# A change to a kernel

A Trainium2 kernel in raw Bass. Each change is traced through the code before it is run; then its result is given, and at the end why.

## The inputs

The reference program's inputs, by name, type and shape:

~~~text
x: float32 [8, 512, 288]
cond_1152: float32 [8, 288]
L0_cond_P: float32 [288, 64]
L0_cond_W: float32 [2016, 288]
L0_cond_b: float32 [2016]
L1_cond_w_adaln: float32 [288, 1728]
L1_cond_b_adaln: float32 [1728]
L1_cond_w_qkv: float32 [288, 864]
L1_cond_b_qkv: float32 [864]
L1_cond_w_proj: float32 [288, 288]
L1_cond_b_proj: float32 [288]
L1_cond_w_gate: float32 [288, 4]
L1_cond_w1: float32 [4, 288, 1152]
L1_cond_b1: float32 [4, 1152]
L1_cond_w2: float32 [4, 1152, 288]
L1_cond_b2: float32 [4, 288]
~~~

## The kernel

This version passes the check below. Parts that the changes do not touch are left out, as marked.

~~~python
from contextlib import ExitStack
import concourse.bass as bass
from concourse import mybir
F32 = mybir.dt.float32
F32R = mybir.dt.float32r
BF16 = mybir.dt.bfloat16
ALU = mybir.AluOpType
ACT = mybir.ActivationFunctionType
AX = mybir.AxisListType
NB, T, C = 8, 512, 288
NT = T // 128
D = 64
CH = 96
NCH = C // CH
NH = 16
HD = C // NH
HP = 7
MT = 5
MROWS = [HP * HD] * 4 + [2 * C - 4 * HP * HD]
NPAIR = 6
KROWS = NPAIR * HD
NPART = 3
SCALE = HD ** -0.5
NE = 4
HID = 1152
HT = HID // 128
STACK = 96
XW = 256 + STACK
VW = 20
NSQ = 16
NG = NE * NB
# ... lines 32 to 34 left out
UP_DONE, DIAG_DONE = range(1, 3)
def vf_step(piece):
    return 3 + piece * 2 // 3
MODS_AT = tuple(range(19, 31))
GATES_AT = (60, 62)
SQ0 = 31
TAYLOR = [1.0]
for _k in range(1, 12):
    TAYLOR.append(TAYLOR[-1] / _k)
def build(nc, x, condT, P, WT, bU, w_adaln, b_adaln, w_qkv, b_qkv, w_proj, b_proj, w_gate, w1, b1T, w2, b2, out):
    up_d = nc.dram_tensor("up_scratch", (NB, D, D), F32).ap()
    gate_d = nc.dram_tensor("gate_scratch", (NB, 2, C), F32).ap()
    rot_d = nc.dram_tensor("rot_scratch", (NB, D, C), F32).ap()
    mod_d = nc.dram_tensor("mod_scratch", (NB, 128, 12), F32).ap()
    qk_d = nc.dram_tensor("qk_scratch", (2 * NH, NPART, HD, T), BF16).ap()
    xn_d = nc.dram_tensor("xn_scratch", (NB, 128, 5, T), F32).ap()
    with ExitStack() as ctx:
        def sb(name, shape, dt=F32, c=ctx):
            return c.enter_context(nc.sbuf_tensor(name, shape, dt))
        def sem(name):
            return ctx.enter_context(nc.semaphore(name))
        R = [ctx.enter_context(nc.psum_tensor(f"ringR{k}", [128, 512], F32)) for k in range(2)]
        ST = [ctx.enter_context(nc.psum_tensor(f"ringS{k}", [128, 2, 512], F32)) for k in range(2)]
        OB = [ctx.enter_context(nc.psum_tensor(f"bankO{k}", [128, 512], F32)) for k in range(2)]
# ... lines 59 to 72 left out
        wql = sb("wql", [128, 2, 3 * C], F32R, ab)
        bqk = sb("bqk", [128, MT], F32, ab)
        bv = sb("bv", [128, C], F32, ab)
        U = sb("U", [CH, NCH, D], F32, ab)
# ... lines 77 to 79 left out
        A = sb("A", [CH, NCH, D], F32, a)
        V0 = sb("V0", [CH, D], F32, a)
        a0m = sb("a0m", [CH, 2], F32, a)
        maskge = sb("maskge", [CH, D], F32, a)
        striu = sb("striu", [D, D], F32, a)
        Es = sb("Es", [CH, D], F32, a)
        sc = sb("sc", [CH, 16], F32, a)
        t1 = sb("t1", [CH, D], F32, a)
        cc = sb("cc", [CH, D], F32, a)
        VT = sb("VT", [D, C], F32, a)
        XX = sb("XX", [D, 2, D], F32, a)
        Y = sb("Y", [D, D], F32, a)
        UT = sb("UT", [D, C], F32, a)
        dd = sb("dd", [D, 4], F32, a)
        sT = sb("sT", [CH, NCH, NB], F32, a)
        cT = sb("cT", [CH, NCH, NB], F32, a)
        eT = sb("eT", [CH, NCH, NB], F32, a)
        wad = sb("wad", [CH, NCH, 6 * C], F32, a)
        wad2 = sb("wad2", [CH, NCH, 4, STACK], F32, a)
        bad = sb("bad", [1, 6 * C], F32, a)
        bad2 = sb("bad2", [1, 4, STACK], F32, a)
        modt = sb("modt", [128, NB, 12], F32, a)
        gts = sb("gts", [NB, 2, C], F32, a)
        wts = sb("wts", [CH, 4, NCH, 512], F32, a)
        vf = sb("vf", [NB, D * D], F32, a)
        bUs = sb("bUs", [D, D], F32, a)
        Ab = sb("Ab", [D, NB, D], F32, a)
        A2 = sb("A2", [D, NB, D], F32, a)
        A3 = sb("A3", [D, NB, D], F32, a)
        A4 = sb("A4", [D, NB, D], F32, a)
        Bk = sb("Bk", [D, NB, D], F32, a)
        RR = sb("RR", [D, NB, D], F32, a)
        RT = sb("RT", [D, NB, D], F32, a)
        L = sb("L", [D, NB, D], F32, a)
        rs = sb("rs", [D, NB], F32, a)
        nrm = sb("nrm", [NB, 2], F32, a)
        pw = sb("pw", [NB, 2, NSQ], F32, a)
        fs = sb("fs", [NB, NSQ + 1], F32, a)
        fq = sb("fq", [NB, NSQ], F32, a)
        dg = sb("dg", [NB, NB, NSQ + 1], F32, a)
        fsb = sb("fsb", [D, NB, NSQ + 1], F32, a)
        Gs = sb("Gs", [D, NB, C], F32, a)
        a.close()
        Qs = sb("Qs", [128, NH, T], BF16, ab)
        Ks = sb("Ks", [128, NH, T], BF16, ab)
        PT = sb("PT", [128, 2, NT, T], F32, ab)
        Va = sb("Va", [128, NT, NH, VW], F32, ab)
        xin = sb("xin", [128, NT, C], F32, ab)
        xT = sb("xT", [CH, NCH, T], F32, ab)
        zT = sb("zT", [D, T], F32, ab)
        oTh = sb("oTh", [VW, T], F32, ab)
        st6 = sb("st6", [128, 2, NT, 6], F32, ab)
        mv = sb("mv", [128, 2, NT, 2], F32, ab)
        ve = sb("ve", [128, 2, NT], F32, ab)
        rstd = sb("rstd", [128, 2, NT], F32, ab)
        xh = sb("xh", [128, NT, XW], F32, ab)
        F = sb("F", [128, 3, T], F32, ab)
        prt = sb("prt", [128, 2, NPART, T], BF16, ab)
        Hh = sb("Hh", [128, 3, T], F32R, ab)
        Hl = sb("Hl", [128, 2, T], F32R, ab)
        Nh = sb("Nh", [128, 3, T], F32R, ab)
        Nl = sb("Nl", [128, 2, T], F32R, ab)
        QF = sb("QF", [128, 2, T], F32, ab)
        mx = sb("mx", [128, NT, NH // NT, NT], F32, ab)
        mr = sb("mr", [128, 16], F32, ab)
        mp = sb("mp", [128, NPART, 16], BF16, ab)
        mTs = sb("mTs", [48, 2, 128], BF16, ab)
        rec = sb("rec", [128, 2, NT, 2], F32, ab)
        o = sb("o", [128, NT, C], F32, ab)
        gat = sb("gat", [128, 2, C], F32, ab)
        rot = sb("rot", [D, C], F32, ab)
        modf = sb("modf", [128, 12], F32, ab)
        modn = sb("modn", [128, 12], F32, ab)
        yt = sb("yt", [128, 2, C], F32, ab)
        lg = sb("lg", [128, NT, NE], F32, ab)
        k1 = sb("k1", [128, NT, NE], F32, ab)
        k2 = sb("k2", [128, NT, NE], F32, ab)
        us = sb("us", [128, NT, NE], F32, ab)
        l2 = sb("l2", [128, NT, NE], F32, ab)
        m12 = sb("m12", [128, 4, NT], F32, ab)
        ab.close()
        et = sb("et", [128, 4, C])
        gc = sb("gc", [128, 2, C])
        wr = sb("wr", [128, HT, 3, 128], F32)
        vr = sb("vr", [128, HT, C], F32)
        w1h = sb("w1h", [128, HT, 3, 128], F32R)
        w1l = sb("w1l", [128, HT, 2, 128], F32R)
        w2h = sb("w2h", [128, HT, C], F32R)
        w2l = sb("w2l", [128, HT, C], F32R)
        b1s = sb("b1s", [128, NE * HT])
        xn = sb("xn", [128, 2, 5, T], F32R)
        GF = sb("GF", [128, 3, T])
        Gh = sb("Gh", [128, 3, T], F32R)
        Gl = sb("Gl", [128, 3, T], F32R)
        names = """const ld_P ld_cond ld_wad ld_misc ld_wq ld_bU
 e_silu s_silu p_mods mods p_gates gates mod_out gate_out p_vf vf_ready vf_out up_in expm_pool expm_ps expm_dve expm_act
 p_sq sq_ready rotm p_rot rot_ready rot_out
 qrE qrD sigma upd a0 V_ready XT_ready p_Y Y_ready p_X p_U U_ready
 wq_split dch pch
 kones vones ld_x ld_rot ld_modf ld_modn ld_gat
 xT_ps xT_sb z_ps z_sb delta_ps xrot bst mvf var_eps rstd_f xh_f1 hT_ps hF hHi hLo
 qk_ps qkF qkh qkr qkm qkl v_ps v_sb s_ps smax mparts mT_ps mT_sb st_ps expd av_ps avT tok_ps orec o_sb oT_ps oT_sb proj_ps yg x2_1
 bst2 mvn var_eps2 rstd_n xh_n nT_ps nF nHi nLo xn_out
 gl_ps lgc top g_exp cw_ready cwT_ps cwT_sb b2_ps b2g x2_2
 ld_b1 w_free w_hi w_lo m1_ps gelu ghi glo m2_ps eg acc apart""".split()
        S = {n: sem(n) for n in names}
        qin = [sem(f"qk_in_quad{k}") for k in range(4)]
        wraw = [sem(f"w_raw{t}") for t in range(HT)]
        ld_wt = [sem(f"ld_wt{k}") for k in range(4)]
        parts_out = [sem(f"parts_out{k}") for k in range(2)]
        m_in = [sem(f"max_in{k}") for k in range(2)]
        ld_xn = [sem(f"ld_xn{k}") for k in range(2)]
        ld_gc = [sem(f"ld_gc{k}") for k in range(2)]
        yout = sem("y_stored")
        block = ctx.enter_context(nc.Block())
        def fixed(i, n):
            return isinstance(i, int) and i == n
        def parts_stored(i, m):
            return (i * (3 - m % 2) + (m // 2 + 1)) * NPART * 16
        tok = OB[1][:, 0:NT * 2 * VW].rearrange("p (t s d) -> p t s d", t=NT, s=2)
        def m1_bank(t):
            return (ST[0][:, 0, :], ST[0][:, 1, :], ST[1][:, 0, :])[t % 3]
        def m2_bank(t):
            return (R[0][:], R[1][:], OB[0][:], OB[1][:])[t]
        def behind(i, h, n, first):
            return (i, h - n) if h >= n else None if first else (i - 1, h - n + NH)
        def quad_before(i, h):
            return (i, h // 4 - 1) if h else (i - 1, 3)
        XT_AT, Z_AT, DELTA_AT, NORM_AT, HT_AT, HLO_AT = 1, 3, 5, 6, 7, 10
        QK_AT = {10: (0,), 11: (1,), 12: (2,), 13: (3, 4)}
        V_AT = 9
        OT_AT, NORM2_AT = 11, 15
        PROJ_AT = {12: (0, 1), 14: (2, 3)}
        NT_AT, GATE_AT, CW_AT, B2_AT = 2, 4, 7, 8
        def wait_apart(engine, sem, value):
            engine.wait_ge(sem, value)
            engine.sem_inc(S["apart"], 1)
        def bc(ap, shape):
            return ap.to_broadcast(shape)
        @block.sync
        def _(sp):
            sp.dma_start(A[:], P.rearrange("(t p) d -> p t d", p=CH)).then_inc(S["ld_P"], 16)
            sp.dma_start(cT[:], condT.rearrange("(t p) b -> p t b", p=CH)).then_inc(S["ld_cond"], 16)
            def load_wt(n):
                sp.dma_start(wts[:, n % 4], WT[:, n * 512:(n + 1) * 512].rearrange("(t p) n -> p t n", p=CH))\
                    .then_inc(ld_wt[n % 4], 16)
            for n in range(4):
                load_wt(n)
            sp.dma_start(bUs[:], bU).then_inc(S["ld_bU"], 16)
            for n in range(4, 8):
                sp.wait_ge(S["p_vf"], n - 3)
                load_wt(n)
            sp.dma_start(wad[:], w_adaln.rearrange("(t p) n -> p t n", p=CH)).then_inc(S["ld_wad"], 16)
            sp.dma_start(bad[:], b_adaln.rearrange("(o n) -> o n", o=1)).then_inc(S["ld_wad"], 16)
            for k, s in enumerate((0, 1, 3, 4)):
                for r in range(3):
                    sp.dma_start(wad2[:, :, k, 32 * r:32 * r + 32],
                                 w_adaln[:, s * C + 256:(s + 1) * C].rearrange("(t p) n -> p t n", p=CH)).then_inc(S["ld_wad"], 16)
                    sp.dma_start(bad2[:, k, 32 * r:32 * r + 32],
                                 b_adaln[s * C + 256:(s + 1) * C].rearrange("(o n) -> o n", o=1)).then_inc(S["ld_wad"], 16)
            sp.wait_ge(S["vf_ready"], 8)
            sp.dma_start(up_d.rearrange("b i j -> b (i j)"), vf[:]).then_inc(S["vf_out"], 16)
            sp.wait_ge(S["vf_out"], 16)
            sp.dma_start(Ab[:], up_d.rearrange("b i j -> i b j")).then_inc(S["up_in"], 16)
            sp.dma_start(wqr[:, 0:2, :], w_qkv[0:256, :].rearrange("(t p) n -> p t n", p=128)).then_inc(S["ld_wq"], 16)
            sp.dma_start(wgr[:, 0:2, :], w_gate[0:256, :].rearrange("(t p) n -> p t n", p=128)).then_inc(S["ld_wq"], 16)
            for r in range(3):
                sp.dma_start(wqr[32 * r:32 * r + 32, 2, :], w_qkv[256:C, :]).then_inc(S["ld_wq"], 16)
                sp.dma_start(wgr[32 * r:32 * r + 32, 2, :], w_gate[256:C, :]).then_inc(S["ld_wq"], 16)
            sp.dma_start(wp[:], w_proj.rearrange("(t p) n -> p t n", p=CH)).then_inc(S["ld_misc"], 16)
            sp.dma_start(b2s[:], b2).then_inc(S["ld_misc"], 16)
            for m in range(MT):
                sp.dma_start(bqk[0:MROWS[m], m:m + 1],
                             b_qkv[m * HP * HD:m * HP * HD + MROWS[m]].rearrange("(p o) -> p o", o=1)).then_inc(S["ld_misc"], 16)
            sp.dma_start(bv[:], b_qkv[2 * C:3 * C].partition_broadcast(128)).then_inc(S["ld_misc"], 16)
            sp.dma_start(bp[:], b_proj.partition_broadcast(128)).then_inc(S["ld_misc"], 16)
            sp.wait_ge(S["mods"], 8)
            sp.dma_start(mod_d.rearrange("b p k -> p b k"), modt[:]).then_inc(S["mod_out"], 16)
            sp.wait_ge(S["gates"], 2)
            sp.dma_start(gate_d, gts[:]).then_inc(S["gate_out"], 16)
            sp.wait_ge(S["rot_ready"], 8)
            sp.dma_start(rot_d.rearrange("b d n -> d b n"), Gs[:]).then_inc(S["rot_out"], 16)
            sp.wait_ge(S["rot_out"], 16)
            sp.wait_ge(S["mod_out"], 16)
            sp.wait_ge(S["gate_out"], 16)
            sp.wait_ge(S["wq_split"], 5)
            def load_front(i):
                if not (isinstance(i, int) and i == 0):
                    wait_apart(sp, S["xrot"], i * NT)
                    sp.wait_ge(S["xT_ps"], i * 3)
                    sp.wait_ge(S["delta_ps"], i * NT)
                    wait_apart(sp, S["hF"], i * 3)
                sp.dma_start(xin[:], x[i].rearrange("(t p) c -> p t c", p=128)).then_inc(S["ld_x"], 16)
                sp.dma_start(rot[:], rot_d[i]).then_inc(S["ld_rot"], 16)
                sp.dma_start(modf[:], mod_d[i]).then_inc(S["ld_modf"], 16)
            def load_tail(i):
                if not (isinstance(i, int) and i == 0):
                    wait_apart(sp, S["nF"], i * 3)
                    wait_apart(sp, S["b2g"], i * NT)
                sp.dma_start(modn[:], mod_d[i]).then_inc(S["ld_modn"], 16)
                sp.dma_start(gat[:], gate_d[i].partition_broadcast(128)).then_inc(S["ld_gat"], 16)
            def store_parts(i):
                for m in range(MT):
                    wait_apart(sp, S["qkl"], i * MT + m + 1)
                    n = MROWS[m] // HD
                    for p in range(NPART):
                        sp.dma_start(qk_d[m * HP:m * HP + n, p], prt[0:MROWS[m], m % 2, p, :]).then_inc(parts_out[m % 2], 16)
            def load_quad(i, q):
                if q == 0:
                    sp.wait_ge(parts_out[0], parts_stored(i, 4))
                    wait_apart(sp, parts_out[1], parts_stored(i, 3))
                if not (isinstance(i, int) and i == 0):
                    wait_apart(sp, S["st_ps"], (i - 1) * 32 + 8 * q + 8)
                h = 4 * q
                for stack, base, groups in ((Ks, NH, ((0, 3, 0), (3, 2, 0), (5, 1, 0))), (Qs, 0, None)):
                    if groups:
                        for g, n, p in groups:
                            src = qk_d[base + h:base + h + 4, p:p + n].rearrange("h p d t -> (p d) h t")
                            sp.dma_start(stack[g * HD:(g + n) * HD, h:h + 4, :], src).then_inc(qin[q], 16)
                    else:
                        for g, p in enumerate((0, 0, 0, 1, 1, 2)):
                            src = qk_d[base + h:base + h + 4, p].rearrange("h d t -> d h t")
                            sp.dma_start(stack[g * HD:(g + 1) * HD, h:h + 4, :], src).then_inc(qin[q], 16)
            def load_max(i, q):
                wait_apart(sp, S["mT_sb"], i * 4 + q + 1)
                sp.dma_start(Qs[KROWS:KROWS + NPART, 4 * q:4 * q + 4, :], mTs[:, q % 2, :]).then_inc(m_in[q % 2], 16)
            def store_xn(i):
                sp.wait_ge(S["nHi"], i * 4 + 4)
                wait_apart(sp, S["nLo"], i * 2 + 2)
                sp.dma_start(xn_d[i, :, 0:2, :], Nh[:, 0:2, :].bitcast(F32)).then_inc(S["xn_out"], 16)
                sp.dma_start(xn_d[i, :, 2:4, :], Nl[:].bitcast(F32)).then_inc(S["xn_out"], 16)
                sp.dma_start(xn_d[i, 0:STACK, 4, :], Nh[0:STACK, 2, :].bitcast(F32)).then_inc(S["xn_out"], 16)
            load_front(0)
            store_parts(0)
            for q in range(4):
                load_quad(0, q)
            def sequence(i, first=False, second=False, last=False):
                early = not (first or second)
                if not last:
                    load_front(i + 1)
                if not first:
                    load_max(i - 1, 3)
                    load_quad(i, 2)
                load_max(i, 0)
                if early:
                    store_xn(i - 2)
                if not first:
                    load_quad(i, 3)
                    load_tail(i - 1)
                load_max(i, 1)
                load_max(i, 2)
                if not last:
                    store_parts(i + 1)
                    load_quad(i + 1, 0)
                    load_quad(i + 1, 1)
            def load_expert(e):
                for t in range(HT):
                    if not (isinstance(e, int) and e == 0):
                        wait_apart(sp, S["w_hi"], e * HT * 2)
                        wait_apart(sp, S["w_lo"], e * HT * 3)
                    cols = slice(t * 128, (t + 1) * 128)
                    sp.dma_start(wr[:, t, 0:2, :], w1[e, 0:256, cols].rearrange("(c p) n -> p c n", p=128)).then_inc(wraw[t], 16)
                    for r in range(3):
                        sp.dma_start(wr[32 * r:32 * r + 32, t, 2, :], w1[e, 256:C, cols]).then_inc(wraw[t], 16)
                    sp.dma_start(vr[:, t, :], w2[e, cols, :]).then_inc(wraw[t], 16)
            sequence(0, first=True)
            sequence(1, second=True)
            with sp.Fori(2, NB - 1) as i:
                sequence(i)
            sequence(NB - 1, last=True)
            load_max(NB - 1, 3)
            store_xn(NB - 2)
            load_tail(NB - 1)
            sp.wait_ge(S["st_ps"], NB * 32)
            sp.wait_ge(S["av_ps"], NB * 32)
            sp.wait_ge(S["v_sb"], NB * NT)
            load_expert(0)
            store_xn(NB - 1)
            sp.wait_ge(S["xn_out"], NB * 48)
            sp.wait_ge(S["x2_2"], NB * NT)
            sp.dma_start(b1s[:], b1T).then_inc(S["ld_b1"], 16)
            def group_loads(e, pair, u, peeled=False):
                b = pair * 2 + u
                if not peeled:
                    g1 = e * NB + pair * 2 + (u - 1)
                    wait_apart(sp, S["m1_ps"], g1 * HT)
                    wait_apart(sp, S["eg"], g1 * NT)
                sp.dma_start(xn[:, u, 0:4, :].bitcast(F32), xn_d[b, :, 0:4, :]).then_inc(ld_xn[u], 16)
                sp.dma_start(xn[0:STACK, u, 4, :].bitcast(F32), xn_d[b, 0:STACK, 4, :]).then_inc(ld_xn[u], 16)
                sp.dma_start(gc[:, u, :], gate_d[b, 1, :].partition_broadcast(128)).then_inc(ld_gc[u], 16)
            group_loads(0, 0, 0, peeled=True)
            group_loads(0, 0, 1, peeled=True)
            load_expert(1)
            with sp.Fori(1, NB // 2) as p:
                for u in range(2):
                    group_loads(0, p, u)
            with sp.Fori(1, NE - 1) as e:
                with sp.Fori(0, NB // 2) as p:
                    for u in range(2):
                        group_loads(e, p, u)
                load_expert(e + 1)
            with sp.Fori(0, NB // 2) as p:
                for u in range(2):
                    group_loads(NE - 1, p, u)
            with sp.Fori(0, NB) as b:
                wait_apart(sp, S["acc"], ((NE - 1) * NB) * NT + (b + 1) * NT)
                sp.dma_start(out[b].rearrange("(t p) c -> p t c", p=128), X2[:, b]).then_inc(yout, 16)
            sp.wait_ge(yout, NB * 16)
        @block.gpsimd
        def _(pool):
            chain = [0]
            def link(ins):
                chain[0] += 1
                ins.then_inc(S["pch"], 1)
                pool.wait_ge(S["pch"], chain[0])
            link(pool.memset(ident[:], 0.0))
            link(pool.affine_select(out=ident[:], in_=ident[:], compare_op=ALU.not_equal, fill=1.0, base=0,
                                    pattern=[[-1, 128]], channel_multiplier=1))
            link(pool.tensor_copy(identb[:], ident[:]))
            link(pool.memset(ones[:], 1.0))
            link(pool.memset(nhalf[:], -0.5))
            link(pool.memset(modt[:], 0.0))
            link(pool.memset(maskge[:], 1.0))
            link(pool.affine_select(out=maskge[:], in_=maskge[:], compare_op=ALU.is_ge, fill=0.0, base=0,
                                    pattern=[[-1, D]], channel_multiplier=1))
            link(pool.memset(striu[:], 1.0))
            link(pool.affine_select(out=striu[:], in_=striu[:], compare_op=ALU.is_gt, fill=0.0, base=0,
                                    pattern=[[1, D]], channel_multiplier=-1))
            for t in range(NSQ):
                pool.memset(pw[:, 0, t:t + 1], 2.0 ** t).then_inc(S["pch"], 1)
                pool.memset(pw[:, 1, t:t + 1], 2.0 ** -(t + 1)).then_inc(S["pch"], 1)
            chain[0] += 2 * NSQ
            pool.wait_ge(S["pch"], chain[0])
            pool.memset(sc[:, 15:16], 0.0).then_inc(S["const"], 1)
            pool.wait_ge(S["s_silu"], 2)
            pool.tensor_tensor(sT[:], cT[:], eT[:], ALU.mult).then_inc(S["s_silu"], 1)
            pool.wait_ge(S["up_in"], 16)
            pool.wait_ge(S["ld_bU"], 16)
            pool.tensor_tensor(Ab[:], Ab[:], bc(bUs[:].unsqueeze(1), [D, NB, D]), ALU.add).then_inc(S["expm_pool"], 1)
            pool.wait_ge(S["expm_dve"], FLAGS_DONE)
            pool.tensor_tensor(dg[:], bc(ident[0:NB, 0:NB].unsqueeze(2), [NB, NB, NSQ + 1]),
                               bc(fs[:].unsqueeze(1), [NB, NB, NSQ + 1]), ALU.mult).then_inc(S["expm_pool"], 1)
            pool.wait_ge(S["ld_wq"], 128)
            pool.tensor_copy(wqh[:, 0:2, :], wqr[:, 0:2, :]).then_inc(S["wq_split"], 1)
            pool.tensor_copy(wqh[0:STACK, 2, :], wqr[0:STACK, 2, :]).then_inc(S["wq_split"], 1)
            pool.tensor_copy(wgh[:, 0:2, :], wgr[:, 0:2, :]).then_inc(S["wq_split"], 1)
            pool.tensor_copy(wgh[0:STACK, 2, :], wgr[0:STACK, 2, :]).then_inc(S["wq_split"], 1)
            pool.wait_ge(S["wq_split"], 4)
            link(pool.tensor_tensor(wql[:], wqr[:, 0:2, :], wqh[:, 0:2, :].bitcast(F32), ALU.subtract))
            link(pool.tensor_tensor(wgl[:], wgr[:, 0:2, :], wgh[:, 0:2, :].bitcast(F32), ALU.subtract))
            link(pool.tensor_tensor(wqh[64:96, 2, :], wqr[64:96, 2, :], wqh[64:96, 2, :].bitcast(F32), ALU.subtract))
            pool.tensor_tensor(wgh[64:96, 2, :], wgr[64:96, 2, :], wgh[64:96, 2, :].bitcast(F32), ALU.subtract)\
                .then_inc(S["wq_split"], 1)
            pool.wait_ge(S["sq_ready"], 2 * NSQ)
            pool.tensor_tensor(RT[:], RT[:], bc(ident[0:D, 0:D].unsqueeze(1), [D, NB, D]), ALU.subtract).then_inc(S["rotm"], 1)
            pool.wait_ge(S["rot_out"], 16)
            pool.wait_ge(S["mod_out"], 16)
            pool.wait_ge(S["gate_out"], 16)
            pool.wait_ge(S["p_rot"], NB)
            pool.memset(Ks[96:128], 1.0).then_inc(S["kones"], 1)
            pool.wait_ge(S["kones"], 1)
            pool.memset(Va[:, :, :, HD:HD + 1], 1.0).then_inc(S["vones"], 1)
            pool.wait_ge(S["vones"], 1)
            pool.memset(Va[:, :, :, HD + 1:VW], 0.0).then_inc(S["vones"], 1)
            def eps_pow(i, k, mean_sem, out_sem, chain_sem):
                wait_apart(pool, mean_sem, i * NT + NT)
                pool.tensor_scalar(ve[:, k], mv[:, k, :, 1], 1.0, 1e-6, ALU.mult, ALU.add).then_inc(chain_sem, 1)
                wait_apart(pool, chain_sem, i + 1)
                pool.tensor_tensor(rstd[:, k], ve[:, k], nhalf[:], ALU.pow).then_inc(out_sem, 1)
            def split_front(i):
                for c in range(3):
                    rows = 128 if c < 2 else STACK
                    wait_apart(pool, S["hF"], i * 3 + c + 1)
                    if c == 0 and not fixed(i, 0):
                        wait_apart(pool, S["v_ps"], i * NT)
                    pool.tensor_copy(Hh[0:rows, c, :], F[0:rows, c, :]).then_inc(S["hHi"], 1)
                pool.wait_ge(S["hHi"], i * 4 + 3)
                pool.tensor_tensor(Hh[32:64, 2, :], F[32:64, 2, :], Hh[32:64, 2, :].bitcast(F32), ALU.subtract)\
                    .then_inc(S["hHi"], 1)
                pool.wait_ge(S["hHi"], i * 4 + 4)
            def last_parts(i, tiles=range(MT)):
                for m in tiles:
                    pool.wait_ge(S["qkm"], i * MT + m + 1)
                    pool.tensor_tensor(prt[0:MROWS[m], m % 2, 2, :], QF[0:MROWS[m], m % 2, :],
                                       prt[0:MROWS[m], m % 2, 1, :], ALU.subtract).then_inc(S["qkl"], 1)
            def split_expert(e, tiles=range(HT)):
                for t in tiles:
                    wait_apart(pool, wraw[t], e * 80 + 80)
                    if not (isinstance(e, int) and e == 0):
                        wait_apart(pool, S["m2_ps"], (e * NB - 1) * HT + (t + 1))
                    pool.tensor_copy(w1h[:, t, 0:2, :], wr[:, t, 0:2, :]).then_inc(S["w_hi"], 1)
                    pool.tensor_copy(w1h[0:STACK, t, 2, :], wr[0:STACK, t, 2, :]).then_inc(S["w_free"], 1)
                    pool.tensor_copy(w2h[:, t, :], vr[:, t, :]).then_inc(S["w_hi"], 1)
                    pool.wait_ge(S["w_hi"], e * (2 * HT) + (2 * t + 2))
                    pool.wait_ge(S["w_free"], e * HT + (t + 1))
                    pool.tensor_tensor(w1l[:, t], wr[:, t, 0:2, :], w1h[:, t, 0:2, :].bitcast(F32), ALU.subtract)\
                        .then_inc(S["w_lo"], 1)
                    pool.wait_ge(S["w_lo"], e * (3 * HT) + (3 * t + 1))
                    pool.tensor_tensor(w1h[64:96, t, 2, :], wr[64:96, t, 2, :], w1h[64:96, t, 2, :].bitcast(F32),
                                       ALU.subtract).then_inc(S["w_lo"], 1)
                    pool.wait_ge(S["w_lo"], e * (3 * HT) + (3 * t + 2))
                    pool.tensor_tensor(w2l[:, t, :], vr[:, t, :], w2h[:, t, :].bitcast(F32), ALU.subtract)\
                        .then_inc(S["w_lo"], 1)
            def split_tail(i):
                for c in range(3):
                    rows = 128 if c < 2 else STACK
                    wait_apart(pool, S["nF"], i * 3 + c + 1)
                    if c == 0 and not fixed(i, 0):
                        pool.wait_ge(S["xn_out"], i * 48)
                        wait_apart(pool, S["gl_ps"], i)
                    pool.tensor_copy(Nh[0:rows, c, :], F[0:rows, c, :]).then_inc(S["nHi"], 1)
                pool.wait_ge(S["nHi"], i * 4 + 3)
                pool.tensor_tensor(Nh[32:64, 2, :], F[32:64, 2, :], Nh[32:64, 2, :].bitcast(F32), ALU.subtract)\
                    .then_inc(S["nHi"], 1)
                pool.wait_ge(S["nHi"], i * 4 + 4)
            def sequence(i, first=False, second=False, last=False):
                for h in range(NH):
                    if h == NT_AT and not (first or second):
                        split_tail(i - 2)
                    if h == NORM_AT and not last:
                        eps_pow(i + 1, 0, S["mvf"], S["rstd_f"], S["var_eps"])
                    if h == HT_AT and not last:
                        split_front(i + 1)
                    if h in QK_AT and not last:
                        last_parts(i + 1, QK_AT[h])
                    if h == NORM2_AT and not first:
                        eps_pow(i - 1, 1, S["mvn"], S["rstd_n"], S["var_eps2"])
            eps_pow(0, 0, S["mvf"], S["rstd_f"], S["var_eps"])
            split_front(0)
            last_parts(0)
            sequence(0, first=True)
            sequence(1, second=True)
            with pool.Fori(2, NB - 1) as i:
                sequence(i)
            sequence(NB - 1, last=True)
            split_tail(NB - 2)
            split_expert(0, range(0, 3))
            eps_pow(NB - 1, 1, S["mvn"], S["rstd_n"], S["var_eps2"])
            split_tail(NB - 1)
            split_expert(0, range(3, HT))
            with pool.Fori(1, NE) as e:
                split_expert(e)
        @block.scalar
        def _(act):
            act.wait_ge(S["ld_cond"], 16)
            act.activation(eT[:], cT[:], ACT.Exp, scale=-1.0).then_inc(S["e_silu"], 1)
            def side(k):
                for n in range(8):
                    if k == vf_step(3 * n + 2):
                        act.wait_ge(S["p_vf"], n + 1)
                        act.activation(vf[:, n * 512:(n + 1) * 512], bank[2 + n % 2][0:NB, :], ACT.Copy).then_inc(S["vf_ready"], 1)
                if k == MODS_AT[-1]:
                    act.wait_ge(S["p_mods"], 1)
# ... lines 533 to 580 left out
            act.wait_ge(S["rot_out"], 16)
            act.wait_ge(S["ld_misc"], 16 * (4 + MT))
            act.wait_ge(S["wq_split"], 5)
            def xT_out(i):
                for c in range(NCH):
                    act.wait_ge(S["xT_ps"], i * 3 + c + 1)
                    act.activation(xT[:, c, :], R[c % 2][0:CH, :], ACT.Copy).then_inc(S["xT_sb"], 1)
            def z_out(i):
                act.wait_ge(S["z_ps"], i + 1)
                act.activation(zT[:], R[1][0:D, :], ACT.Copy).then_inc(S["z_sb"], 1)
            def hT_out(i, nosplit=False):
                act.wait_ge(S["ld_modf"], i * 16 + 16)
                for c in range(3):
                    rows = 128 if c < 2 else STACK
                    act.wait_ge(S["hT_ps"], i * 3 + c + 1)
                    if c == 0 and not fixed(i, 0):
                        act.wait_ge(S["hHi"], i * 4)
                        act.wait_ge(S["hLo"], i * 2)
                        if not fixed(i, 1):
                            act.wait_ge(S["nHi"], (i - 2) * 4)
                            act.wait_ge(S["nLo"], (i - 2) * 2)
                    act.activation(F[0:rows, c, :], R[c % 2][0:rows, :], ACT.Identity, scale=modf[0:rows, 3 + c:4 + c],
                                   bias=modf[0:rows, c:c + 1]).then_inc(S["hF"], 1)
            def qk_out(i, tiles=range(MT)):
                for m in tiles:
                    rows = MROWS[m]
                    act.wait_ge(S["qk_ps"], i * MT + m + 1)
                    if m >= 2:
                        act.wait_ge(S["qkl"], i * MT + (m - 1))
                        act.wait_ge(parts_out[m % 2], parts_stored(i, m - 2))
                    elif not fixed(i, 0):
                        act.wait_ge(S["qkl"], i * MT)
                        act.wait_ge(parts_out[m % 2], parts_stored(i - 1, 4 - m % 2))
                    src = R[(m + 1) % 2][0:rows, :]
# ... lines 615 to 617 left out
            def mT_out(i, q):
                act.wait_ge(S["mT_ps"], i * 4 + q + 1)
                if q >= 2 or not fixed(i, 0):
                    act.wait_ge(m_in[q % 2], (i * 2 + q // 2) * 16)
                act.activation(mTs[:, q % 2, :], R[0][0:48, 0:64].bitcast(BF16), ACT.Copy).then_inc(S["mT_sb"], 1)
            def exps(i, h, k):
                act.wait_ge(S["st_ps"], i * 32 + (2 * h + k + 1))
                if h >= 2 or not fixed(i, 0):
                    act.wait_ge(S["av_ps"], i * 32 + (2 * (h - 2) + k + 1))
                act.activation(PT[:, h % 2, 2 * k:2 * k + 2, :], ST[k][:], ACT.Exp, scale=SCALE)\
                    .then_inc(S["expd"], 1)
            def av_out(i, h):
                act.wait_ge(S["av_ps"], i * 32 + (2 * h + 2))
                if h or not fixed(i, 0):
                    act.wait_ge(S["tok_ps"], i * NH + h)
                act.activation(oTh[:], OB[0][0:VW, :], ACT.Copy).then_inc(S["avT"], 1)
            def oT_out(i):
                for c in range(NCH):
                    act.wait_ge(S["oT_ps"], i * 3 + c + 1)
                    act.activation(xT[:, c, :], R[c % 2][0:CH, :], ACT.Copy).then_inc(S["oT_sb"], 1)
# ... lines 638 to 650 left out
            def gate_exp(i):
                act.wait_ge(S["top"], i + 1)
                act.activation(m12[:, 3, :], m12[:, 2, :], ACT.Exp).then_inc(S["g_exp"], 1)
            def cwT_out(i):
                act.wait_ge(S["cwT_ps"], i + 1)
                act.activation(zT[0:NE, :], R[0][0:NE, :], ACT.Copy).then_inc(S["cwT_sb"], 1)
# ... lines 657 to 733 left out
        def _(v):
            chain = [0]
            def link(ins):
                chain[0] += 1
                ins.then_inc(S["dch"], 1)
                v.wait_ge(S["dch"], chain[0])
# ... lines 740 to 745 left out
            def poly(k, dst):
                c = TAYLOR[4 * k:4 * k + 4]
                link(v.tensor_scalar(dst[:], A3[:], c[3], None, ALU.mult))
                link(v.scalar_tensor_tensor(dst[:], A2[:], c[2], dst[:], ALU.mult, ALU.add))
                link(v.scalar_tensor_tensor(dst[:], Ab[:], c[1], dst[:], ALU.mult, ALU.add))
                return v.scalar_tensor_tensor(dst[:], I8, c[0], dst[:], ALU.mult, ALU.add)
            def view8(b):
                return b[0:D].rearrange("p (b j) -> p b j", b=NB)
# ... lines 754 to 781 left out
            def square(t):
                v.wait_ge(S["p_sq"], 2 * t + 2)
                flag = bc(fsb[:, :, t:t + 1].bitcast(mybir.dt.int32), [D, NB, D])
                for dst, src in ((RR, bank[2]), (RT, bank[3])):
                    v.copy_predicated(dst[:], flag, view8(src)).then_inc(S["sq_ready"], 1)
# ... lines 787 to 791 left out
                def signal(ins):
                    chain[0] += 1
                    ins.then_inc(S["dch"], 1)
# ... lines 795 to 843 left out
            def xrot(i):
                v.wait_ge(S["ld_x"], i * 16 + 16)
                for t in range(NT):
                    v.wait_ge(S["delta_ps"], i * NT + t + 1)
                    v.tensor_tensor(X2[:, i, t, :], R[t % 2][:, 0:C], xin[:, t, :], ALU.add).then_inc(S["xrot"], 1)
                for t in range(NT):
                    wait_apart(v, S["xrot"], i * NT + t + 1)
                    v.bn_stats(st6[:, 0, t, :], X2[:, i, t, :]).then_inc(S["bst"], 1)
                for t in range(NT):
                    wait_apart(v, S["bst"], i * NT + t + 1)
                    v.bn_aggr(mv[:, 0, t, :], st6[:, 0, t, :]).then_inc(S["mvf"], 1)
            def normalise(i, k, ready, done):
                v.wait_ge(ready, i + 1)
                for t in range(NT):
                    v.tensor_scalar(xh[:, t, 0:256], X2[:, i, t, 0:256], mv[:, k, t, 0:1], rstd[:, k, t:t + 1],
                                    ALU.subtract, ALU.mult).then_inc(done, 1)
                    last = X2[:, i, t, 256:C]
                    v.tensor_scalar(xh[:, t, 256:XW].rearrange("p (r n) -> p r n", r=3),
                                    bc(last.unsqueeze(1), [128, 3, 32]), mv[:, k, t, 0:1], rstd[:, k, t:t + 1],
                                    ALU.subtract, ALU.mult).then_inc(done, 1)
            def norm_front(i):
                if not fixed(i, 0):
                    v.wait_ge(S["hT_ps"], i * 3)
                    if not fixed(i, 1):
                        v.wait_ge(S["nT_ps"], (i - 2) * 3)
                normalise(i, 0, S["rstd_f"], S["xh_f1"])
            def h_lo(i):
                if not (isinstance(i, int) and i == 0):
                    v.wait_ge(S["v_ps"], i * NT)
                for c in range(2):
                    v.wait_ge(S["hHi"], i * 4 + c + 1)
                    v.tensor_tensor(Hl[:, c, :], F[:, c, :], Hh[:, c, :].bitcast(F32), ALU.subtract).then_inc(S["hLo"], 1)
            def qk_parts(i, tiles=range(MT)):
                for m in tiles:
                    rows, s = MROWS[m], m % 2
                    v.wait_ge(S["qkF"], i * MT + m + 1)
                    v.wait_ge(S["qkh"], i * MT + m + 1)
                    v.tensor_tensor(QF[0:rows, s, :], QF[0:rows, s, :], prt[0:rows, s, 0, :], ALU.subtract)\
                        .then_inc(S["qkr"], 1)
                    v.wait_ge(S["qkr"], i * MT + m + 1)
                    v.tensor_copy(prt[0:rows, s, 1, :], QF[0:rows, s, :]).then_inc(S["qkm"], 1)
            def v_out(i):
                v.wait_ge(S["av_ps"], i * 32)
                for t in range(NT):
                    v.wait_ge(S["v_ps"], i * NT + t + 1)
                    v.tensor_tensor(Va[:, t, :, 0:HD], R[t % 2][:, 0:C].rearrange("p (h d) -> p h d", h=NH),
                                    bv[:].rearrange("p (h d) -> p h d", h=NH), ALU.add).then_inc(S["v_sb"], 1)
            def maxima(i, h):
                q, s = h // 4, h % 4
                for t in range(NT):
                    v.wait_ge(S["s_ps"], i * 64 + (4 * h + t + 1))
                    v.tensor_reduce(mx[:, q, s, t:t + 1], R[t % 2][:], AX.X, ALU.max, negate=True).then_inc(S["smax"], 1)
# ... lines 896 to 910 left out
            def o_out(i, p):
                v.wait_ge(S["tok_ps"], i * NH + 2 * p + 2)
                src = tok
                v.reciprocal(rec[:, p % 2], src[:, :, :, HD]).then_inc(S["orec"], 1)
                v.wait_ge(S["orec"], i * 8 + p + 1)
                if p == 0:
                    v.wait_ge(S["oT_ps"], i * 3)
                v.tensor_tensor(o[:, :, 2 * p * HD:2 * (p + 1) * HD].rearrange("p t (s d) -> p t s d", s=2),
                                src[:, :, :, 0:HD], bc(rec[:, p % 2].unsqueeze(3), [128, NT, 2, HD]), ALU.mult)\
                    .then_inc(S["o_sb"], 1)
            def x2_attn(i, tiles=range(NT)):
                v.wait_ge(S["ld_gat"], i * 16 + 16)
                for pair in range(min(tiles) // 2, max(tiles) // 2 + 1):
                    two, base = (2 * pair, 2 * pair + 1), i * 8 + 4 * pair
                    for t in two:
# ... lines 926 to 933 left out
                    for t in two:
                        wait_apart(v, S["x2_1"], i * NT + t + 1)
                        v.bn_stats(st6[:, 1, t, :], X2[:, i, t, :]).then_inc(S["bst2"], 1)
                for t in range(NT) if max(tiles) == NT - 1 else ():
                    wait_apart(v, S["bst2"], i * NT + t + 1)
                    v.bn_aggr(mv[:, 1, t, :], st6[:, 1, t, :]).then_inc(S["mvn"], 1)
            def norm_tail(i):
                v.wait_ge(S["nT_ps"], i * 3)
                fronts = i + 3 if not isinstance(i, int) else min(i + 3, NB)
                v.wait_ge(S["hT_ps"], fronts * 3)
                normalise(i, 1, S["rstd_n"], S["xh_n"])
            def n_lo(i):
                for c in range(2):
                    v.wait_ge(S["nHi"], i * 4 + c + 1)
                    v.tensor_tensor(Nl[:, c, :], F[:, c, :], Nh[:, c, :].bitcast(F32), ALU.subtract).then_inc(S["nLo"], 1)
            def seq(base, per, done=0):
                n = [done]
                def step(ins):
                    n[0] += 1
                    ins.then_inc(S["lgc"], 1)
                    v.wait_ge(S["lgc"], base * per + n[0])
                return step, n
            NLG = 20
            def first_of(step, mask, eq):
                step(v.tensor_copy(mask[:, :, 0:1], eq[:, :, 0:1]))
                step(v.tensor_scalar(us[:, :, 0:1], eq[:, :, 0:1], -1.0, 1.0, ALU.mult, ALU.add))
                for e in range(1, NE):
                    step(v.tensor_tensor(mask[:, :, e:e + 1], eq[:, :, e:e + 1], us[:, :, 0:1], ALU.mult))
                    if e + 1 < NE:
                        step(v.tensor_tensor(us[:, :, 0:1], us[:, :, 0:1], mask[:, :, e:e + 1], ALU.subtract))
            def first_expert(i):
                step, n = seq(i, NLG)
                v.wait_ge(S["gl_ps"], i + 1)
                step(v.tensor_copy(lg[:], R[0][:, 0:NT * NE].rearrange("p (t e) -> p t e", t=NT)))
                step(v.tensor_reduce(m12[:, 0, :], lg[:], AX.X, ALU.max))
                step(v.tensor_tensor(l2[:], lg[:], bc(m12[:, 0, :].unsqueeze(2), [128, NT, NE]), ALU.is_equal))
                first_of(step, k1, l2)
                assert n[0] == NLG // 2
            def second_expert(i):
                step, n = seq(i, NLG, NLG // 2)
                step(v.scalar_tensor_tensor(l2[:], k1[:], -3.0e38, lg[:], ALU.mult, ALU.add))
                step(v.tensor_reduce(m12[:, 1, :], l2[:], AX.X, ALU.max))
                step(v.tensor_tensor(l2[:], l2[:], bc(m12[:, 1, :].unsqueeze(2), [128, NT, NE]), ALU.is_equal))
                first_of(step, k2, l2)
                v.tensor_tensor(m12[:, 2, :], m12[:, 1, :], m12[:, 0, :], ALU.subtract).then_inc(S["top"], 1)
                assert n[0] == NLG
# ... lines 980 to 992 left out
            def b2_add(i):
                for t in range(NT):
                    v.wait_ge(S["b2_ps"], i * NT + t + 1)
                    v.tensor_tensor(yt[:, t % 2, :], R[(t + 1) % 2][:, 0:C], gat[:, 1, :], ALU.mult).then_inc(S["b2g"], 1)
                    v.wait_ge(S["b2g"], i * NT + t + 1)
                    v.tensor_tensor(X2[:, i, t, :], X2[:, i, t, :], yt[:, t % 2, :], ALU.add).then_inc(S["x2_2"], 1)
# ... lines 999 to 1082 left out
        def _(pe):
# ... lines 1084 to 1162 left out
            def products(dst, lhsT, rhs, done):
                for b in range(NB):
                    last = mm(dst[0:D, b * D:(b + 1) * D], lhsT[:, b, :], rhs[:, b, :], start=True, stop=True)
                last.then_inc(done, 1)
# ... lines 1167 to 1208 left out
            pe.wait_ge(S["wq_split"], 5)
            pe.wait_ge(S["ld_misc"], 16 * (4 + MT))
            read = [None, None]
            def ring(k, done, value):
                if read[k % 2] is not None:
                    pe.wait_ge(*read[k % 2])
                read[k % 2] = (done, value)
                return R[k % 2]
            def transposed(i, src, width, ps, readers):
                for c in range(3):
                    rows = min(width, (XW if width == 128 else C) - c * width)
                    r = ring(c, readers, i * 3 + c + 1)
                    for t in range(NT):
                        last = pe.transpose(r[0:rows, t * 128:(t + 1) * 128], src[:, t, c * width:c * width + rows], ident[:])
                    last.then_inc(ps, 1)
            def split_mm(dst, left, right, n):
                (lh, ll), (rh, rl) = left, right
                k = 0
                for c in range(2):
                    for p, q in ((lh, rh), (ll, rh), (lh, rl)):
                        mm(dst, p(c), q(c), start=(k == 0), stop=False)
                        k += 1
                return mm(dst, lh(2), rh(2), start=False, stop=True)
            def f_xT(i):
                pe.wait_ge(S["ld_x"], i * 16 + 16)
                transposed(i, xin, CH, S["xT_ps"], S["xT_sb"])
            def f_z(i):
                pe.wait_ge(S["xT_sb"], i * 3 + 3)
                r = ring(1, S["z_sb"], i + 1)
                for c in range(NCH):
                    last = mm(r[0:D, :], U[:, c, :], xT[:, c, :], start=(c == 0), stop=(c == NCH - 1))
                last.then_inc(S["z_ps"], 1)
            def f_delta(i):
                pe.wait_ge(S["z_sb"], i + 1)
                pe.wait_ge(S["ld_rot"], i * 16 + 16)
                for t in range(NT):
                    r = ring(t, S["xrot"], i * NT + t + 1)
                    mm(r[:, 0:C], zT[:, t * 128:(t + 1) * 128], rot[:], start=True, stop=True).then_inc(S["delta_ps"], 1)
            def f_hT(i):
                pe.wait_ge(S["xh_f1"], i * 8 + 8)
                transposed(i, xh, 128, S["hT_ps"], S["hF"])
            def f_qk(i, tiles=range(MT)):
                pe.wait_ge(S["hHi"], i * 4 + 4)
                pe.wait_ge(S["hLo"], i * 2 + 2)
                for m in tiles:
                    rows = MROWS[m]
                    cols = slice(m * HP * HD, m * HP * HD + rows)
                    r = ring(m + 1, S["qkh"], i * MT + m + 1)
                    split_mm(r[0:rows, :],
                             (lambda c: wqh[0:128 if c < 2 else STACK, c, cols], lambda c: wql[:, c, cols]),
                             (lambda c: Hh[0:128 if c < 2 else STACK, c, :], lambda c: Hl[:, c, :]), 512)\
                        .then_inc(S["qk_ps"], 1)
            def m_v(i):
                for t in range(NT):
                    tok = slice(t * 128, (t + 1) * 128)
                    r = ring(t, S["v_sb"], i * NT + t + 1)
                    split_mm(r[:, 0:C],
                             (lambda c: Hh[0:128 if c < 2 else STACK, c, tok], lambda c: Hl[:, c, tok]),
                             (lambda c: wqh[0:128 if c < 2 else STACK, c, 2 * C:3 * C], lambda c: wql[:, c, 2 * C:3 * C]), C)\
                        .then_inc(S["v_ps"], 1)
            def m_scores(i, h, t):
                r = ring(t, S["smax"], i * 64 + (4 * h + t + 1))
                mm(r[:], Qs[0:KROWS, h, t * 128:(t + 1) * 128], Ks[0:KROWS, h, :], start=True, stop=True)\
                    .then_inc(S["s_ps"], 1)
            def m_shifted(i, h, k):
                if h % 4 == 0 and k == 0:
                    pe.wait_ge(m_in[h // 4 % 2], (i * 2 + (h // 8 + 1)) * 16)
                if h or not fixed(i, 0):
                    pe.wait_ge(S["expd"], i * 32 + (2 * h - 1 + k))
                for n in range(2):
                    kt = 2 * k + n
                    last = mm(ST[k][:, n, :], Ks[0:KROWS + NPART, h, kt * 128:(kt + 1) * 128], Qs[0:KROWS + NPART, h, :],
                              start=True, stop=True)
                last.then_inc(S["st_ps"], 1)
            def m_av(i, h, k):
                if h == 0 and k == 0:
                    pe.wait_ge(S["v_sb"], i * NT + NT)
                if k == 0 and (h or not fixed(i, 0)):
                    pe.wait_ge(S["avT"], i * NH + h)
                pe.wait_ge(S["expd"], i * 32 + (2 * h + k + 1))
                for kt in (2 * k, 2 * k + 1):
                    last = mm(OB[0][0:VW, :], Va[:, kt, h, :], PT[:, h % 2, kt, :], start=(kt == 0), stop=(kt == NT - 1))
                last.then_inc(S["av_ps"], 1)
            def m_tok(i, h):
                p = h // 2
                if h % 2 == 0 and (p or not fixed(i, 0)):
                    pe.wait_ge(S["o_sb"], i * 8 + p)
                wait_apart(pe, S["avT"], i * NH + (h + 1))
                for t in range(NT):
                    last = pe.transpose(tok[:, t, h % 2, :], oTh[:, t * 128:(t + 1) * 128], ident[0:VW, 0:VW])
                last.then_inc(S["tok_ps"], 1)
            def m_mT(i, q):
                pe.wait_ge(S["mparts"], i * 16 + 4 * q + 4)
                r = ring(0, S["mT_sb"], i * 4 + q + 1)
                pe.sem_inc(S["apart"], 1)
                pe.transpose(r[0:48, 0:64].bitcast(BF16), mp[:].rearrange("p k n -> p (k n)"), identb[:])\
                    .then_inc(S["mT_ps"], 1)
            def t_oT(i):
                pe.wait_ge(S["o_sb"], i * 8 + 8)
                transposed(i, o, CH, S["oT_ps"], S["oT_sb"])
            def t_proj(i, tiles=range(NT)):
                pe.wait_ge(S["oT_sb"], i * 3 + 3)
                for t in tiles:
                    r = ring(t, S["yg"], i * 8 + (4 * (t // 2) + t % 2 + 1))
                    for c in range(NCH):
                        last = mm(r[:, 0:C], xT[:, c, t * 128:(t + 1) * 128], wp[:, c, :], start=(c == 0), stop=(c == NCH - 1))
                    last.then_inc(S["proj_ps"], 1)
            def t_nT(i):
                pe.wait_ge(S["xh_n"], i * 8 + 8)
                transposed(i, xh, 128, S["nT_ps"], S["nF"])
            def t_gate(i):
                pe.wait_ge(S["nHi"], i * 4 + 4)
                pe.wait_ge(S["nLo"], i * 2 + 2)
                r = ring(0, S["lgc"], i * 20 + 1)
                for t in range(NT):
                    tok = slice(t * 128, (t + 1) * 128)
                    last = split_mm(r[:, t * NE:(t + 1) * NE],
                                    (lambda c: Nh[0:128 if c < 2 else STACK, c, tok], lambda c: Nl[:, c, tok]),
                                    (lambda c: wgh[0:128 if c < 2 else STACK, c, :], lambda c: wgl[:, c, :]), NE)
                last.then_inc(S["gl_ps"], 1)
            def t_cwT(i):
                pe.wait_ge(S["cw_ready"], i * 6 + 6)
                r = ring(0, S["cwT_sb"], i + 1)
                for t in range(NT):
                    last = pe.transpose(r[0:NE, t * 128:(t + 1) * 128], lg[:, t, :], ident[:])
                last.then_inc(S["cwT_ps"], 1)
            def t_b2(i):
                pe.wait_ge(S["cwT_sb"], i + 1)
                for t in range(NT):
                    r = ring(t + 1, S["b2g"], i * NT + t + 1)
                    mm(r[:, 0:C], zT[0:NE, t * 128:(t + 1) * 128], b2s[:], start=True, stop=True).then_inc(S["b2_ps"], 1)
            def sequence(i, first=False, second=False, last=False):
                for h in range(NH):
                    st, av, tk = (behind(i, h, n, first) for n in (8, 10, 11))
                    if h % 4 == 0:
                        pe.wait_ge(qin[h // 4], (i + 1) * 144)
                    if av:
                        m_av(*av, 0)
# ... lines 1347 to 1428 left out
                def hidden(t):
                    pe.wait_ge(S["w_lo"], e * (3 * HT) + 3 * (t + 1))
                    if later or t >= 3:
                        pe.wait_ge(S["gelu"], g * HT + (t - 2))
                    split_mm(m1_bank(t),
                             (lambda c: w1h[0:128 if c < 2 else STACK, t, c, :], lambda c: w1l[:, t, c, :]),
                             (lambda c: xn[:, u, c, :] if c < 2 else xn[0:STACK, u, 4, :], lambda c: xn[:, u, 2 + c, :]), 512)\
                        .then_inc(S["m1_ps"], 1)
                def combine(t):
                    pe.wait_ge(S["glo"], g * HT + (t + 1))
                    if t == 0 and later:
                        pe.wait_ge(S["eg"], g * NT)
                    for m in range(NT):
                        tok = slice(m * 128, (m + 1) * 128)
                        dst = m2_bank(m)[:, 0:C]
                        mm(dst, Gh[:, t % 3, tok], w2h[:, t, :], start=(t == 0), stop=False)
                        mm(dst, Gh[:, t % 3, tok], w2l[:, t, :], start=False, stop=False)
                        last = mm(dst, Gl[:, t % 3, tok], w2h[:, t, :], start=False, stop=(t == HT - 1))
                    last.then_inc(S["m2_ps"], 1)
# ... lines 1448 to 1461 left out
def kernel(**inputs):
# ... lines 1463 to 1466 left out
    W = get("L0_cond_W")
    iu, ju = _np.triu_indices(D, k=1)
    WT = _np.zeros((C, D * D), W.dtype)
# ... lines 1470 to 1480 left out
    args = [nc.dram_tensor(f"in_{k}", a.shape, F32, kind="ExternalInput").ap() for k, a in arrays.items()]
    y = nc.dram_tensor("out_y", (NB, T, C), F32, kind="ExternalOutput").ap()
# ... lines 1483 to 1486 left out
~~~

## The check

Each version is built for the chip and then run in the instruction-level simulator with its race detector on. The run must end, and the outputs must be finite and agree with the reference within bounds. A version can fail by a data race, a semaphore race, a deadlock, NaN or inf, wrong values, a read of memory that it has not written, or a refusal by the build. The simulator fills memory that was never written with NaN and refuses most reads of bytes that still belong to an earlier tile.

## Change 1, to the kernel above

~~~diff
--- before.py
+++ after.py
@@ -278,8 +278,8 @@
                     wait_apart(sp, S["b2g"], i * NT)
                 sp.dma_start(modn[:], mod_d[i]).then_inc(S["ld_modn"], 16)
                 sp.dma_start(gat[:], gate_d[i].partition_broadcast(128)).then_inc(S["ld_gat"], 16)
-            def store_parts(i):
-                for m in range(MT):
+            def store_parts(i, tiles=range(MT)):
+                for m in tiles:
                     wait_apart(sp, S["qkl"], i * MT + m + 1)
                     n = MROWS[m] // HD
                     for p in range(NPART):
@@ -327,9 +327,11 @@
                     load_quad(i, 3)
                     load_tail(i - 1)
                 load_max(i, 1)
+                if not last:
+                    store_parts(i + 1, (0, 1))
                 load_max(i, 2)
                 if not last:
-                    store_parts(i + 1)
+                    store_parts(i + 1, (2, 3, 4))
                     load_quad(i + 1, 0)
                     load_quad(i + 1, 1)
             def load_expert(e):
~~~

### Trace

1. The hunks in order.
   - `store_parts(i, tiles=range(MT))`: signature and loop only. It touches `prt`, `qk_d`, `qkl` and `parts_out`.
   - In the SP `sequence`, the stores of tiles 0 and 1 of image i+1 move between `load_max(i, 1)` and `load_max(i, 2)`. Tiles 2, 3, 4 stay after `load_max(i, 2)`. No wait, shape or index inside the stores changes.

2. Are the increments still the same set? Tiles 0 to 4 are stored once per image and `range(MT)` still serves image 0. `parts_out[0]` gains 3·48 per image and `parts_out[1]` 2·48, which agrees with `parts_stored`: (i·3+3)·48 for tile 4 and (i·2+2)·48 for tile 3. The order on each semaphore is 0, 2, 4 and 1, 3 as before. Tile 2's `qkl` follows ACT's wait `parts_out[m % 2], parts_stored(i, m - 2)`, so two stores do not mix on one count. Closed.

3. Can the earlier wait deadlock? Tile 0 waits `qkl` at (i+1)·5+1 and tile 1 at (i+1)·5+2. Pool makes them at h = 10 and 11 (`QK_AT = {10: (0,), 11: (1,), ...}`). Is `load_max(i, 2)`, now held behind them, needed by then? Its DMA lets `m_shifted` for head 8 pass, `m_in[0]` at (2i+2)·16. The shift lags eight heads, so that head falls at step 0 of image i+1. `mT_out` needs it only at q = 0 of image i+1; q = 2 needs `load_max(i, 0)` and q = 3 `load_max(i, 1)`, both issued earlier. At steps 10 to 12 the shifted heads are 2, 3, 4, served by loads 0 and 1. No cycle in the printed lines. PE's `sequence` is partly left out, so the exact place inside a step is unseen.

4. Is `prt` still whole when stored? `wait_apart(sp, S["qkl"], ...)` covers Pool's last part, which waits `qkm`, behind `qkh`. ACT overwrites the slot only after `parts_out`. Closed.

5. Which `qk_d` bytes do the moved stores write? `qk_d[m * HP:m * HP + n, p]` with HP = 7: tile 0 writes rows 0 to 6, tile 1 rows 7 to 13. There is one `qk_d` for all images. Who still reads these rows for image i? `load_quad(i, q)` reads `qk_d[base + h ...]` with base 0 for Qs: q = 0 rows 0-3, q = 1 rows 4-7, q = 2 rows 8-11, q = 3 rows 12-15.

6. Is each read finished before the store? The printed completion wait for a quad is PE's `pe.wait_ge(qin[h // 4], (i + 1) * 144)` at h = 0, 4, 8, 12. Tile 0's `qkl` stems from products scheduled at step 10, after quads 0 and 1: ordered. Tile 1, step 11: quad 1 at step 4 and quad 2 at step 8 are ordered. Quad 3 is awaited at step 12, after step 11, while tile 1 overwrites its rows 12 and 13.

7. Does SP itself order it? Between `load_quad(i, 3)` and the store stand `load_tail(i - 1)`, `load_max(i, 1)` (waits `mT_sb` at 4i+2, quad 1's maxima) and the `qkl` wait. None waits on `qin[3]`. The Trainium skill's DMA page says DMAs of one queue or engine are not ordered; only the full completion semaphore is an order. Issue after the load is therefore no cover.

8. What covered it before? `load_max(i, 2)` waits `mT_sb` at 4i+3, from `m_mT(i, 2)`, which needs `mparts` of heads 8 to 11. Those come from scores through head 11, so the transpose plausibly sits in step 12 or later, past the `qin[3]` wait. Its place in PE's `sequence` is left out. Moving the store ahead removes that path.

9. Trips. i = 0: `load_quad(0, 3)` is issued before the sequence and the store of image 1 follows with no `qin[3]` path, though far apart in time. Middle, i = 3: quad 3 issues after `st_ps` 2·32+32 = 96, around step 7, and tile 1 stores at step 11, nearer. At i = 7 `last` skips the stores.

10. Weighing: counts, slots and progress hold. The one fault is a DRAM write of rows 12 and 13 of `qk_d` against the quad 3 read with nothing ordering them; it is present from the first trip unless the unseen PE order puts tile 1's products after step 12's wait. The forecast is a data race.

Verdict before the run: it fails with a data race (chance of passing: 12 in 100).

### Result

The version failed with a data race.

~~~text
RaceCondition: Single-core race (core 0)
WRITE(qk_scratch) without proper synchronization with prior op READ(qk_scratch) that updates qk_in_quad3 to 240, but this WRITE only waited on qk_in_quad3 >= 144. Both are SDMA packets (numbered per (queue, engine) ring, over the whole run, in the order their producers registered them): prior is packets on HWDGE queue of SP (qSPDynamicHW) engines 0,1,2,3,4,5,6,7,8 (#171 on engine 0); current is packets on HWDGE queue of SP (qSPDynamicHW) engines 0,1,2,3,4,5,6 (#181 on engine 0): the two DMAs spray these bytes over their engines differently (or the simulator does not know which engine moves whi [cut]
Prior Instruction I-292 :  SP DMACopy out=[dt.bfloat16@Qs_set+301056:[[8192, 18], [512, 4], [1, 512]]] in=[dt.bfloat16@qk_scratch_set+331776:[[512, 18], [27648, 4], [1, 512]]] queue=qSPDynamicHW mode=Copy oob_is_err=True cce_op=AluOpType.bypass single_packet=False ant_dge_precooked=True  update:S[qk_in_quad3]+=16
Current Instruction I-308 :  SP DMACopy out=[dt.bfloat16@qk_scratch_set+193536:[[27648, 7], [512, 18], [1, 512]]] in=[dt.bfloat16@prt_set+1536:[[3072, 126], [1, 1], [1, 512]]] queue=qSPDynamicHW mode=Copy oob_is_err=True cce_op=AluOpType.bypass single_packet=False ant_dge_precooked=False  update:S[parts_out1]+=16
~~~

## Trying a fix

Steps 6 and 7 found it. I-308 is tile 1's store of image 2; I-292, raising `qk_in_quad3` to 240 = 144 + 6·16, is image 1's sixth quad 3 load. The store needs all nine loads: `qin[3]` at (i + 1) * 144. The message is cut after "engine moves whi".

~~~diff
--- before.py
+++ after.py
@@ -329,4 +329,5 @@
                 load_max(i, 1)
                 if not last:
+                    sp.wait_ge(qin[3], (i + 1) * 144)
                     store_parts(i + 1, (0, 1))
                 load_max(i, 2)
~~~

All nine loads of quad 3 have landed before rows 12 and 13 are overwritten, and the two early stores stay early. SP issued those loads before this wait, so it cannot block on itself. The next increments of `qin[3]` come from later SP loads, ordered after the wait. Tile 0 stays covered by PE's waits on quads 0 and 1. The remaining risk is a second fault from the later `load_max(i, 2)`, which rests partly on left-out PE lines. Chance of passing: 88 in 100.

The patched version passed the check.

The pass confirms that a wait on quad 3's full count ends the reported race; the early stores remain, though the patched version was not run on a chip. "The store needs all nine loads" is too wide: only the six `Qs` copies read rows 12 and 13, and the count cannot single them out. Placed before tile 0, whose rows 0 to 6 lie outside quad 3, the wait also holds that store, which does not need it. That tile 0 is covered by PE's waits on quads 0 and 1 rests on the place of its products in PE's `sequence`, which is left out.

## Why change 1 failed

The rule, from the Trainium skill's DMA page: a DMA has finished only at its full completion count, and one SP queue orders nothing across engines. Before the change the store stood behind `load_max(i, 2)`, whose `mT_sb` wait likely lay past PE's wait on `qin[3]`; that PE order is left out. A chip could be harmed too: next-image queries could enter image 1's scores (not run).

The trace in hindsight. The trace's forecast was right, for the right cause. Step 7 decided it, with the overlapping rows from step 5.

Step 8's protector and the exact PE positions in steps 3 and 6 rest on left-out lines. Step 10's "present from the first trip" is not borne out: the reported pair falls in `sequence(1, second=True)`. The printed code speaks against the earlier pair. `load_front(1)` is issued behind quad 3 of image 0, its 128-partition `xin` load runs on all 16 engines, and image 1's products depend on its `ld_x` count. Within one engine's queue a later packet's write comes after an earlier packet's read, a point step 7 leaves out. In `sequence(1, second=True)` the front load is issued ahead of quad 3, so that cover is gone.

The patched version keeps the early stores and ends, which settles step 3's doubt about deadlock for that version.

To carry over. When a DRAM scratch buffer is reused per image and its stores move earlier on a queue, list the rows each moved store overwrites and find, for every pending load of them, an order that the store follows: the load's full completion count, or that of a later DMA of the same queue which runs on every engine the load used. Issue order alone puts a write after an earlier read only within one engine's ring.
